# A change to a kernel

A Trainium2 kernel in raw Bass. Each change is traced through the code before it is run; then its result is given, and at the end why.

## The inputs

From the reference program:

~~~python
kernel_name = 'mk_adj_ffn_d1_adj_256_57b0e8'
~~~

The reference program's inputs, by name, type and shape:

~~~text
x: float32 [128, 128, 256]
adj: float32 [128, 128, 128]
L0_gnn_W: float32 [256, 256]
L0_gnn_a: float32 [512, 1]
L0_ffn_Wr: float32 [256, 8]
L0_ffn_br: float32 [8]
L0_ffn_W1: float32 [8, 256, 256]
L0_ffn_b1: float32 [8, 256]
L0_ffn_g1: float32 [8, 256]
L0_ffn_be1: float32 [8, 256]
L0_ffn_m1: float32 [8, 256]
L0_ffn_v1: float32 [8, 256]
L0_ffn_W2: float32 [8, 256, 256]
L0_ffn_b2: float32 [8, 256]
L0_ffn_g2: float32 [8, 256]
L0_ffn_be2: float32 [8, 256]
L0_ffn_m2: float32 [8, 256]
L0_ffn_v2: float32 [8, 256]
L0_ffn_Wo: float32 [8, 256, 256]
L0_ffn_bo: float32 [8, 256]
~~~

## The kernel

This version passes the check below. Parts that the changes do not touch are left out, as marked.

~~~python
from contextlib import ExitStack
import concourse.bass as bass
from concourse import mybir
F32 = mybir.dt.float32
F32R = mybir.dt.float32r
ALU = mybir.AluOpType
ACT = mybir.ActivationFunctionType
AX_X = mybir.AxisListType.X
P = 128
LN_EPS = 1e-5
ADJ_EPS = 1e-6
BN_EPS = 1e-3
SLOPE = 0.2
def wait(eng, sem, value):
    if isinstance(value, int) and value <= 0:
        return
    eng.wait_ge(sem, value)
def adj_ffn(nc, x, adj, gnn_w, gnn_a, wr, br, w1, b1, g1, be1, m1, v1, w2, b2, g2, be2, m2, v2, wo, bo, out):
    B, N, D = x.shape
    E = wr.shape[1]
    C = D // P
    GB = 4
    T = GB * N
    G = B // GB
    HB = GB // 2
    EC = E * C
    H = T // 2
    Q = 7
# ... lines 29 to 32 left out
    x1_dram = nc.dram_tensor("x1_scratch", (G, P, GB * D), F32, kind="Internal").ap()
    with ExitStack() as ctx:
        def sb(name, shape, dt=F32, stack=ctx):
            return stack.enter_context(nc.sbuf_tensor(name, shape, dt))
        def sem(name, stack=ctx):
            return stack.enter_context(nc.semaphore(name))
# ... lines 39 to 66 left out
        ps_wide = ctx.enter_context(nc.psum_tensor("ps_wide", [P, 2 * C, T], F32))
# ... lines 68 to 82 left out
        X_GROUPS = ((0, 3), (3, 5), (5, 7))
        B11, T1, B21, T2, T4, T3, B22, B12 = range(Q + 1)
        def load_x1(sp, t):
            wait(sp, xT_ready, t)
            sp.dma_start(x1t[:, :, :].rearrange("p b d -> p (b d)"), x1_dram[t]).then_inc(x1_loaded, 16)
        def tile_normalise(dve, t):
            dve.wait_ge(x1_loaded, 16 * (t + 1))
            for b4 in range(GB):
                last = nc.vector.tensor_scalar(x1t[:, b4, :], x1t[:, b4, :], mean_all[:, t, b4:b4 + 1],
                                               rstd_all[:, t, b4:b4 + 1], ALU.subtract, ALU.mult)
            last.then_inc(xn_ready, 1)
        def tile_transpose(pe, t, ps_x):
            pe.wait_ge(xn_ready, t + 1)
            for c in range(C):
                for b4 in range(GB):
                    last = nc.tensor.transpose(ps_x[:, c, b4 * N:(b4 + 1) * N], x1t[:, b4, c * P:(c + 1) * P],
                                               ident[:, :])
            last.then_inc(xT_ready, 1)
        def tile_copy(act, t, ps_x):
            act.wait_ge(xT_ready, t + 1)
            wait(act, xqlo_done, 3 * t)
            for c, (first, step) in enumerate(((B11, B12 - B11), (B21, B22 - B21))):
                last = nc.scalar.activation(xs[:, first:first + step + 1:step, :],
                                            ps_x[:, c, :].rearrange("p (t n) -> p t n", n=H), ACT.Copy)
            last.then_inc(xs_copied, 1)
        def tile_sums(pool, t):
            pool.wait_ge(xs_copied, t + 1)
            nc.gpsimd.tensor_tensor(xs[:, T1, :], xs[:, B12, :], xs[:, B11, :], ALU.subtract).then_inc(xs_sum, 1)
            nc.gpsimd.tensor_tensor(xs[:, T3, :], xs[:, B22, :], xs[:, B12, :], ALU.subtract).then_inc(xs_sum, 1)
            pool.wait_ge(xs_sum, 4 * t + 2)
            nc.gpsimd.tensor_tensor(xs[:, T2, :], xs[:, B22, :], xs[:, T1, :], ALU.subtract).then_inc(xs_sum, 1)
            pool.wait_ge(xs_sum, 4 * t + 3)
            nc.gpsimd.tensor_tensor(xs[:, T4, :], xs[:, B21, :], xs[:, T2, :], ALU.subtract).then_inc(xs_sum, 1)
        def tile_high(act, t, group):
            act.wait_ge(xs_sum, 4 * (t + 1))
            q = slice(*X_GROUPS[group])
            nc.scalar.activation(xq_hi[:, q, :], xs[:, q, :], ACT.Copy).then_inc(xqhi_done, 1)
        def tile_low(dve, t, group):
            dve.wait_ge(xqhi_done, 3 * t + group + 1)
            q = slice(*X_GROUPS[group])
            nc.vector.tensor_tensor(xq_lo[:, q, :], xs[:, q, :], xq_hi[:, q, :].bitcast(F32),
                                    ALU.subtract).then_inc(xqlo_done, 1)
        def product(acc_ps, i, src_hi, src_lo, m, start, stop):
            cols = slice(m * P, (m + 1) * P)
            terms = [(w, s, c) for c in range(C) for w, s in ((w_hi, src_hi), (w_hi, src_lo), (w_lo, src_hi))]
            for n, (w, s, c) in enumerate(terms):
                mm = nc.tensor.matmul(acc_ps, w[:, i, c, cols], s[:, c, :], start=start and n == 0,
                                      stop=stop and n == len(terms) - 1)
            return mm
        def add_group(g):
            p = g % 2
            for b4 in range(GB):
                last = nc.vector.scalar_tensor_tensor(out=acc[:, b4, :], in0=x1[p][:, b4, :],
                                                      scalar=rstd_all[:, g, b4:b4 + 1], in1=acc[:, b4, :],
                                                      op0=ALU.mult, op1=ALU.add)
            last.then_inc(acc_done, 1)
        with ExitStack() as sa:
            def sba(name, shape, dt=F32):
                return sb(name, shape, dt, sa)
            def ps(name, shape):
                return sa.enter_context(nc.psum_tensor(name, shape, F32))
# ... lines 144 to 236 left out
            N_SMALL = 2 * 5 + 3
            K0, K1, K2 = 3, 3 + E, G // 2 - 1
            assert K2 - K1 == E // 2
            def num(g):
                return 2 * g[0] + g[1]
            def ago(g, n):
                q = g[1] - n
                return (g[0] + q // 2, q % 2)
            def exists(g):
                return not isinstance(g[0], int) or 0 <= num(g) < G
            def over_groups(eng, step):
                for i in range(-2, 2 * K0):
                    step((i // 2, i % 2), 0)
                for layer, (low, high) in ((1, (K0, K1)), (2, (K1, K2))):
                    with eng.Fori(low, high) as k:
                        step((k, 0), layer)
                        step((k, 1), layer)
                for i in range(2 * K2, G + 2):
                    step((i // 2, i % 2), 0)
            def is_step(g, n):
                return isinstance(g[0], int) and num(g) == n
            BN_STEP = 0
            ps_x0 = ps_l2
            def second(g):
                return 2 * (g[0] - K1) + g[1]
# ... lines 262 to 264 left out
                def load_x(g):
                    p = g[1]
                    wait(sp, xn_done, num(g) - 1)
                    sp.dma_start(x_sb[p][:, :, :], x_g[num(g)]).then_inc(x_loaded[p], 16)
# ... lines 269 to 319 left out
            def _(pool):
# ... lines 321 to 359 left out
                def step(g, layer):
# ... lines 361 to 371 left out
                    t = ago(g, 3)
                    if exists(t) and not is_step(t, G - 1):
                        p = t[1]
                        pool.wait_ge(stats2_done, num(t) + 1)
# ... lines 376 to 382 left out
                        pool.wait_ge(rstd2_done, num(t) + 1)
                    if exists(t) and not is_step(t, G - 2) and not is_step(t, G - 1):
                        wait(pool, acc_high_done, num(t))
                        nc.gpsimd.tensor_tensor(x1s_high[:, :, :], x1[p][:, HB:, :],
# ... lines 387 to 427 left out
                def normalise(g):
                    p = g[1]
                    act.wait_ge(nb1_done, num(g) + 1)
                    wait(act, xnT_ready, num(g))
                    for b4 in range(GB):
                        last = nc.scalar.activation(xn[:, b4, :], x_sb[p][:, b4, :], ACT.Identity,
                                                    bias=nb1[p][:, b4:b4 + 1], scale=rstd1[p][:, b4:b4 + 1])
                    last.then_inc(xn_done, 1)
# ... lines 436 to 491 left out
            def _(dve):
                def stats_1(g, b4):
                    if b4 == 0:
                        wait(dve, stats1_done, num(g))
                        dve.wait_ge(x_loaded[g[1]], 16 * (g[0] + 1))
                    part = nc.vector.bn_stats(st1[:, b4, :], x_sb[g[1]][:, b4, :])
                    if b4 == GB - 1:
                        part.then_inc(bnst1, 1)
                def stats_2(g, b4):
                    if b4 == 0:
                        wait(dve, stats2_done, num(g))
                        dve.wait_ge(x1_done, num(g) + 1)
                    part = nc.vector.bn_stats(st2[:, b4, :], x1[g[1]][:, b4, :])
                    if b4 == GB - 1:
                        part.then_inc(bnst2, 1)
                def aggregate_1(g):
                    for b4 in range(GB):
                        last = nc.vector.bn_aggr(mv1[g[1]][:, b4, :], st1[:, b4, :])
                    last.then_inc(stats1_done, 1)
                def aggregate_2(g):
                    for b4 in range(GB):
                        last = nc.vector.bn_aggr(mv2[g[1]][:, b4, :], st2[:, b4, :])
                    last.then_inc(stats2_done, 1)
                def step(g, layer):
# ... lines 516 to 519 left out
                    def stats_part(b4):
                        if exists(nxt):
                            stats_1(nxt, b4)
# ... lines 523 to 566 left out
                    if exists(b):
# ... lines 568 to 581 left out
                        last.then_inc(x1_done, 1)
                    with_stats = exists(b) and not is_step(b, G - 1)
                    if exists(a):
                        dve.wait_ge(e_done, num(a) + 1)
# ... lines 586 to 633 left out
                def project(g, graphs):
                    for b4 in graphs:
                        for c in range(C):
                            mm = nc.tensor.matmul(ps_wide[:, b4, 0:D + 2], xnT[:, c, b4 * N:(b4 + 1) * N],
                                                  gw[:, c, :], start=(c == 0), stop=(c == C - 1))
                    return mm
# ... lines 640 to 675 left out
                                last.then_inc(h_low_ready, 1)
                        last.then_inc(h_ready, 1)
                    if exists(g):
                        project(g, range(GB // 2, GB)).then_inc(wh_ready, 1)
                    if exists(nxt):
                        pe.wait_ge(xn_done, num(nxt) + 1)
                        wait(pe, xnT_copied, num(nxt))
                        for c in range(C):
                            wait(pe, (x1_low_done, x1_done)[c], num(b) + 1)
                            for b4 in range(GB):
                                last = nc.tensor.transpose(ps_xT[:, c, b4 * N:(b4 + 1) * N],
                                                           xn[:, b4, c * P:(c + 1) * P], ident[:, :])
                        last.then_inc(xnT_ready, 1)
                    if is_step(g, BN_STEP - 1):
                        pe.wait_ge(small_loaded, 16 * N_SMALL)
                        for r in range(10):
                            last = nc.tensor.transpose(ps_bn[:, r, :], bn_rows[:, r // 5, r % 5, :],
                                                       ident[0:EC, 0:EC])
                        last.then_inc(bn_T, 1)
                over_groups(pe, step)
        with ExitStack() as sbk:
            def sbb(name, shape, dt=F32):
                return sb(name, shape, dt, sbk)
            def psb(name, shape):
                return sbk.enter_context(nc.psum_tensor(name, shape, F32))
            last_ve = sbb("last_ve", [P, GB])
            mean_rstd = sbb("mean_rstd", [P, G, GB])
            feat_sum = sbb("feat_sum", [P, D])
            mean_sum = sbb("mean_sum", [P, 1])
            feat = sbb("feat", [P, D])
            featT = sbb("featT", [P, C, P])
            logits = sbb("logits", [P, E])
            neg_max = sbb("neg_max", [P, 1])
            e_w = sbb("e_w", [P, E])
            e_sum = sbb("e_sum", [P, 1])
            e_rinv = sbb("e_rinv", [P, 1])
            w_node = sbb("w_node", [P, E])
            w_nodeT = sbb("w_nodeT", [E, P])
            bias_out = sbb("bias_out", [P, D])
            v = sbb("v", [P, 3, H])
            z = sbb("z", [P, C, T])
            h1_hi = sbb("h1_hi", [P, C, T], F32R)
            h1_lo = sbb("h1_lo", [P, C, T], F32R)
            h2w = h2
            h2_hi = [sbb(f"h2_hi{i}", [P, C, T], F32R) for i in range(2)]
            h2_lo = [sbb(f"h2_lo{i}", [P, C, T], F32R) for i in range(2)]
            wo_hi = sbb("wo_hi", [P, E, C, D], F32R)
            wo_lo = sbb("wo_lo", [P, E, C, D], F32R)
            ps_y = psb("ps_y", [P, GB, D])
            ps_t = psb("ps_t", [P, C * T])
            ps_t_x = ps_t[:, :].rearrange("p (c n) -> p c n", c=C)
            def semb(name):
                return sem(name, sbk)
            w3_loaded = [semb(f"w3_loaded{i}") for i in range(2)]
            w3_hi_done = semb("w3_hi_done")
            w3_done = semb("w3_done")
            last_ve_done = semb("last_ve_done")
            last_rstd_done = semb("last_rstd_done")
            mean_rstd_done = semb("mean_rstd_done")
            feat_sum_done = semb("feat_sum_done")
            feat_done = semb("feat_done")
            featT_ready = semb("featT_ready")
            featT_copied = semb("featT_copied")
            logits_ready = semb("logits_ready")
            logits_done = semb("logits_done")
            neg_max_done = semb("neg_max_done")
            e_w_done = semb("e_w_done")
            e_sum_done = semb("e_sum_done")
            e_rinv_done = semb("e_rinv_done")
            w_node_done = semb("w_node_done")
            w_rows_ready = semb("w_rows_ready")
            w_bc_done = semb("w_bc_done")
            w_nodeT_ready = semb("w_nodeT_ready")
            w_nodeT_copied = semb("w_nodeT_copied")
            bias_ready = semb("bias_ready")
            bias_out_done = semb("bias_out_done")
            p1_done = semb("p1_done")
            p2_done = semb("p2_done")
            p4_done = semb("p4_done")
            p7_done = semb("p7_done")
            p3_done = semb("p3_done")
            v1_done = semb("v1_done")
            v2_done = semb("v2_done")
            v3_done = semb("v3_done")
            z2_done = semb("z2_done")
            z1_done = semb("z1_done")
            hi1_done = semb("hi1_done")
            lo1_done = semb("lo1_done")
            l2_done = semb("l2_done")
            r2_done = semb("r2_done")
            m2_done = semb("m2_done")
            hi2_done = semb("hi2_done")
            lo2_done = semb("lo2_done")
            l3_done = semb("l3_done")
            res_loaded_b = semb("res_loaded_b")
            resb_done = semb("resb_done")
            out_done = semb("out_done")
            out_stored = semb("out_stored")
            UNITS = E * G
            LEAD = 3
            def unit(t, n):
                return (t + n // E, n % E)
            def uno(u):
                return E * u[0] + u[1]
            def exists_unit(u):
                return not isinstance(u[0], int) or 0 <= uno(u) < UNITS
            def over_tiles(eng, step):
                for n in range(LEAD + 1):
                    step(0, n)
                for n in range(LEAD + 1, LEAD + 1 + E):
                    step(0, n)
                with eng.Fori(1, G - 1) as t:
                    for n in range(LEAD + 1, LEAD + 1 + E):
                        step(t, n)
                for n in range(LEAD + 1, LEAD + 1 + E):
                    step(G - 1, n)
            def starts(u, n):
                return isinstance(u[0], int) and uno(u) == n
            block = sbk.enter_context(nc.Block())
            @block.sync
            def _(sp):
                for p in range(2):
                    sp.wait_ge(x1_stored[p], 16 * (G // 2))
                def body(t, last):
                    if not last:
                        load_x1(sp, t + 1)
                    if isinstance(t, int) and t == 0:
                        for e in range(E):
                            wait(sp, w3_done, e - 1)
                            sp.dma_start(w_half[e % 2].rearrange("p (c n) -> p c n", c=C),
                                         wo[e].rearrange("(c p) n -> p c n", p=P)).then_inc(w3_loaded[e % 2], 16)
                        sp.wait_ge(feat_sum_done, 1)
                    wait(sp, out_stored, 16 * t)
                    sp.dma_start(resb[:, :, :].rearrange("p b d -> p (b d)"), x1_dram[t]).then_inc(res_loaded_b, 16)
                    sp.wait_ge(out_done, 2 * (t + 1))
                    sp.dma_start(out_g[t], resb[:, :, :]).then_inc(out_stored, 16)
                body(0, False)
                with sp.Fori(1, G - 1) as t:
                    body(t, False)
                body(G - 1, True)
                sp.wait_ge(out_stored, 16 * G)
            @block.gpsimd
            def _(pool):
                p = (G - 1) % 2
                pool.wait_ge(last_stats_done, 1)
                nc.gpsimd.tensor_tensor(last_ve[:, :], last_mv[:, :, 1], eps_cols[:, :], ALU.add).then_inc(last_ve_done, 1)
                nc.gpsimd.tensor_tensor(mean_all[:, G - 1, :], last_mv[:, :, 0], ones_cols[:, :], ALU.mult)
                pool.wait_ge(last_ve_done, 1)
                nc.gpsimd.tensor_tensor(rstd_all[:, G - 1, :], last_ve[:, :], minus_half[:, 0:GB],
                                        ALU.pow).then_inc(last_rstd_done, 1)
                pool.wait_ge(last_rstd_done, 1)
                nc.gpsimd.tensor_tensor(mean_rstd[:, :, :], mean_all[:, :, :], rstd_all[:, :, :],
                                        ALU.mult).then_inc(mean_rstd_done, 1)
                for e in range(E):
                    pool.wait_ge(w3_hi_done, e + 1)
                    nc.gpsimd.tensor_tensor(wo_lo[:, e, :, :].rearrange("p c n -> p (c n)"), w_half[e % 2],
                                            wo_hi[:, e, :, :].rearrange("p c n -> p (c n)").bitcast(F32),
                                            ALU.subtract).then_inc(w3_done, 1)
                pool.wait_ge(bias_out_done, 1)
                def body(t, last):
                    pool.wait_ge(res_loaded_b, 16 * (t + 1))
                    nc.gpsimd.tensor_tensor(resb[:, :, :], resb[:, :, :],
                                            bias_out[:, None, :].to_broadcast([P, GB, D]),
                                            ALU.add).then_inc(resb_done, 1)
                    if not last:
                        tile_sums(pool, t + 1)
                body(0, False)
                with pool.Fori(1, G - 1) as t:
                    body(t, False)
                body(G - 1, True)
            @block.scalar
            def _(act):
                def high_1(u):
                    act.wait_ge(z1_done, uno(u) + 1)
                    act.wait_ge(z2_done, uno(u) + 1)
                    wait(act, l2_done, C * uno(u))
                    nc.scalar.activation(h1_hi[:, :, :], z[:, :, :], ACT.Relu).then_inc(hi1_done, 1)
                def copy_sum(u, slot, m, done):
                    cols = slice(C * u[1] + m, C * u[1] + m + 1)
                    nc.scalar.activation(v[:, slot, :], ps_l1[:, 0, 0:H], ACT.Identity, bias=bn_cols[:, 1, cols],
                                         scale=bn_cols[:, 0, cols]).then_inc(done, 1)
                def relu_2(u, m):
                    act.wait_ge(l2_done, C * uno(u) + m + 1)
                    if m == 0:
                        wait(act, lo2_done, uno(u))
                    cols = slice(C * u[1] + m, C * u[1] + m + 1)
                    nc.scalar.activation(h2[:, m, :], ps_l2[:, m, :], ACT.Relu, bias=bn_cols[:, 3, cols],
                                         scale=bn_cols[:, 2, cols]).then_inc(r2_done, 1)
                def high_2(u):
                    act.wait_ge(m2_done, uno(u) + 1)
                    wait(act, l3_done, 2 * (uno(u) - 1))
                    nc.scalar.activation(h2_hi[u[1] % 2][:, :, :], h2w[:, :, :], ACT.Copy).then_inc(hi2_done, 1)
                def step(t, n):
                    new, prev, old = unit(t, n), unit(t, n - 1), unit(t, n - 2)
                    if exists_unit(prev):
                        high_1(prev)
                    if starts(new, 2):
                        act.wait_ge(featT_ready, 1)
                        nc.scalar.activation(featT[:, :, :], ps_t[:, 0:D].rearrange("p (c n) -> p c n", c=C),
                                             ACT.Copy, scale=1.0 / B).then_inc(featT_copied, 1)
                    if exists_unit(new):
                        act.wait_ge(p1_done, uno(new) + 1)
                        wait(act, z1_done, uno(new))
                        copy_sum(new, 0, 0, v1_done)
                    if exists_unit(old):
                        relu_2(old, 1)
                    if new[1] == E - 1 and exists_unit(unit(t, n + 1)):
                        act.wait_ge(p2_done, uno(new) + 1)
                        tile_high(act, unit(t, n + 1)[0], 0)
                    if exists_unit(new):
                        act.wait_ge(p4_done, uno(new) + 1)
                        copy_sum(new, 1, 0, v2_done)
                    if starts(new, 2):
                        act.wait_ge(neg_max_done, 1)
                        nc.scalar.activation(e_w[:, :], logits[:, :], ACT.Exp, bias=neg_max[:, :]).then_inc(e_w_done, 1)
                        act.wait_ge(w_rows_ready, 1)
                        nc.scalar.activation(w_bc[:, :, :], ps_y[:, :, :].rearrange("p b (e n) -> p (b e) n", n=P),
                                             ACT.Copy).then_inc(w_bc_done, 1)
                        act.wait_ge(w_nodeT_ready, 1)
                        nc.scalar.activation(w_nodeT[:, :], ps_t[0:E, 0:P], ACT.Copy).then_inc(w_nodeT_copied, 1)
                    if exists_unit(old):
                        high_2(old)
                    if new[1] == E - 1 and exists_unit(unit(t, n + 1)):
                        tile_high(act, unit(t, n + 1)[0], 1)
                    if exists_unit(new):
                        act.wait_ge(p7_done, uno(new) + 1)
                        wait(act, z2_done, uno(new))
                        copy_sum(new, 2, 1, v3_done)
                    if starts(new, 2):
                        act.wait_ge(bias_ready, 1)
                        nc.scalar.activation(bias_out[:, :], ps_t[:, T:T + D], ACT.Copy).then_inc(bias_out_done, 1)
                    if exists_unit(prev):
                        relu_2(prev, 0)
                    if new[1] == E - 2 and exists_unit(unit(t, n + 2)):
                        tile_copy(act, unit(t, n + 2)[0], ps_t_x)
                    if new[1] == E - 1 and exists_unit(unit(t, n + 1)):
                        act.wait_ge(p3_done, uno(new) + 1)
                        tile_high(act, unit(t, n + 1)[0], 2)
                    if isinstance(new[0], int) and uno(new) < E // 2:
                        for e in range(2 * uno(new), 2 * uno(new) + 2):
                            act.wait_ge(w3_loaded[e % 2], 16 * (e // 2 + 1))
                            nc.scalar.activation(wo_hi[:, e, :, :].rearrange("p c n -> p (c n)"), w_half[e % 2],
                                                 ACT.Copy).then_inc(w3_hi_done, 1)
                over_tiles(act, step)
            @block.vector
            def _(dve):
                def sum_2(u):
                    e = u[1]
                    dve.wait_ge(v3_done, uno(u) + 1)
                    wait(dve, lo1_done, uno(u))
                    nc.vector.scalar_tensor_tensor(out=z[:, 1, :].rearrange("p (t n) -> p t n", n=H),
                                                   in0=ps_l1[:, :, H:T], scalar=bn_cols[:, 0, C * e + 1:C * e + 2],
                                                   in1=v[:, 2:3, :].to_broadcast([P, 2, H]), op0=ALU.mult,
                                                   op1=ALU.add).then_inc(z2_done, 1)
                def sum_1(u):
                    e = u[1]
                    dve.wait_ge(p3_done, uno(u) + 1)
                    dve.wait_ge(v2_done, uno(u) + 1)
                    nc.vector.scalar_tensor_tensor(out=z[:, 0, :], in0=ps_l1[:, 1, :],
                                                   scalar=bn_cols[:, 0, C * e:C * e + 1],
                                                   in1=v[:, 0:2, :].rearrange("p t n -> p (t n)"), op0=ALU.mult,
                                                   op1=ALU.add).then_inc(z1_done, 1)
                def low_1(u):
                    dve.wait_ge(hi1_done, uno(u) + 1)
                    nc.vector.scalar_tensor_tensor(out=h1_lo[:, :, :], in0=z[:, :, :], scalar=0.0,
                                                   in1=h1_hi[:, :, :].bitcast(F32), op0=ALU.max,
                                                   op1=ALU.subtract).then_inc(lo1_done, 1)
                def gate_2(u):
                    e = u[1]
                    dve.wait_ge(r2_done, C * (uno(u) + 1))
                    nc.vector.tensor_tensor(h2w[:, :, :].rearrange("p c (b n) -> p (c b) n", n=N),
                                            h2[:, :, :].rearrange("p c (b n) -> p (c b) n", n=N),
                                            w_bc[:, e:e + 1, :].to_broadcast([P, C * GB, N]),
                                            ALU.mult).then_inc(m2_done, 1)
                def low_2(u):
                    p = u[1] % 2
                    dve.wait_ge(hi2_done, uno(u) + 1)
                    nc.vector.tensor_tensor(h2_lo[p][:, :, :], h2w[:, :, :], h2_hi[p][:, :, :].bitcast(F32),
                                            ALU.subtract).then_inc(lo2_done, 1)
                def out_add(t, half):
                    g = slice(half * HB, (half + 1) * HB)
                    dve.wait_ge(l3_done, 2 * E * t + 2 * E - 1 + half)
                    dve.wait_ge(resb_done, t + 1)
                    nc.vector.tensor_tensor(resb[:, g, :], ps_y[:, g, :], resb[:, g, :],
                                            ALU.add).then_inc(out_done, 1)
                def feature_mean():
                    dve.wait_ge(acc_done, 1)
                    dve.wait_ge(last_rstd_done, 1)
                    add_group(G - 1)
                    dve.wait_ge(mean_rstd_done, 1)
                    nc.vector.reduce_sum(mean_sum[:, :], mean_rstd[:, :, :].rearrange("p g b -> p (g b)"), AX_X)
                    dve.wait_ge(acc_done, 2)
                    nc.vector.tensor_reduce(feat_sum[:, :], acc[:, :, :].rearrange("p b d -> p d b"), AX_X,
                                            ALU.add).then_inc(feat_sum_done, 1)
                    dve.wait_ge(feat_sum_done, 1)
                    nc.vector.tensor_scalar(feat[:, :], feat_sum[:, :], mean_sum[:, :], None,
                                            ALU.subtract).then_inc(feat_done, 1)
                def gate_softmax():
                    dve.wait_ge(logits_ready, 1)
                    nc.vector.tensor_tensor(logits[:, :], ps_t[:, T:T + E], br_sb[:, :],
                                            ALU.add).then_inc(logits_done, 1)
                    dve.wait_ge(logits_done, 1)
                    nc.vector.tensor_reduce(neg_max[:, :], logits[:, :], AX_X, ALU.max,
                                            negate=True).then_inc(neg_max_done, 1)
                    dve.wait_ge(e_w_done, 1)
                    nc.vector.reduce_sum(e_sum[:, :], e_w[:, :], AX_X).then_inc(e_sum_done, 1)
                    dve.wait_ge(e_sum_done, 1)
                    nc.vector.reciprocal(e_rinv[:, :], e_sum[:, :]).then_inc(e_rinv_done, 1)
                    dve.wait_ge(e_rinv_done, 1)
                    nc.vector.tensor_scalar(w_node[:, :], e_w[:, :], e_rinv[:, :], None,
                                            ALU.mult).then_inc(w_node_done, 1)
                def step(t, n):
                    new, prev, old = unit(t, n), unit(t, n - 1), unit(t, n - 2)
                    done = unit(t, n - LEAD)
                    if exists_unit(prev):
                        low_1(prev)
                    if starts(new, 1):
                        feature_mean()
                    if starts(new, 2):
                        gate_softmax()
                        dve.wait_ge(w_bc_done, 1)
                    if exists_unit(old):
                        gate_2(old)
                    if new[1] == E - 1 and exists_unit(unit(t, n + 1)):
                        tile_low(dve, unit(t, n + 1)[0], 0)
                    if done[1] == E - 1 and exists_unit(done):
                        out_add(done[0], 0)
                        out_add(done[0], 1)
                    if exists_unit(new):
                        sum_2(new)
                    if exists_unit(old):
                        low_2(old)
                    if new[1] == E - 1 and exists_unit(unit(t, n + 1)):
                        tile_low(dve, unit(t, n + 1)[0], 1)
                    if exists_unit(new):
                        sum_1(new)
                    if new[1] == E - 1 and exists_unit(unit(t, n + 1)):
                        tile_low(dve, unit(t, n + 1)[0], 2)
                    if new[1] == E - 4 and exists_unit(unit(t, n + 4)):
                        tile_normalise(dve, unit(t, n + 4)[0])
                over_tiles(dve, step)
            @block.tensor
            def _(pe):
                def strassen(out_ps, e, q, start, stop):
                    terms = ((wq_hi, xq_hi), (wq_lo, xq_hi), (wq_hi, xq_lo))
                    for n, (w, x) in enumerate(terms):
                        mm = nc.tensor.matmul(out_ps, w[:, e, q, :], x[:, q, :], start=start and n == 0,
                                              stop=stop and n == len(terms) - 1, skip_group_check=True)
                    return mm
                a_sum, a_p4 = ps_l1[:, 0, 0:H], ps_l1[:, 0, H:T]
                x_p2, x_p5 = ps_l1[:, 1, 0:H], ps_l1[:, 1, H:T]
                def layer_2(u, m):
                    product(ps_l2[:, m, :], u[1], h1_hi, h1_lo, m, True, True).then_inc(l2_done, 1)
                def layer_3(u, half):
                    e = u[1]
                    hi, lo = h2_hi[e % 2], h2_lo[e % 2]
                    per_bank = T // D
                    for b4 in range(half * HB, (half + 1) * HB):
                        cols = slice(b4 * N, (b4 + 1) * N)
                        terms = [(h, w, c) for c in range(C) for h, w in ((hi, wo_hi), (hi, wo_lo), (lo, wo_hi))]
                        for k, (h, w, c) in enumerate(terms):
                            mm = nc.tensor.matmul(ps_y[:, b4, :], h[:, c, cols], w[:, e, c, :],
                                                  start=(e == 0 and k == 0 and b4 % per_bank == 0),
                                                  stop=(e == E - 1 and k == len(terms) - 1
                                                        and b4 % per_bank == per_bank - 1))
                    mm.then_inc(l3_done, 1)
                def step(t, n):
                    new, prev, done = unit(t, n), unit(t, n - 1), unit(t, n - LEAD)
                    e, tile = new[1], new[0]
                    if exists_unit(new):
                        if e == 0:
                            pe.wait_ge(xqlo_done, 3 * tile + 1)
                        wait(pe, z2_done, uno(new))
                        strassen(a_sum, e, 0, True, False).then_inc(p1_done, 1)
                        wait(pe, z1_done, uno(new))
                        strassen(x_p5, e, 1, True, False)
                        strassen(x_p2, e, 2, False, False).then_inc(p2_done, 1)
                    if starts(new, 2):
                        pe.wait_ge(feat_done, 1)
                        for c in range(C):
                            last = nc.tensor.transpose(ps_t[:, c * P:(c + 1) * P], feat[:, c * P:(c + 1) * P],
                                                       ident[:, :])
                        last.then_inc(featT_ready, 1)
                        pe.wait_ge(featT_copied, 1)
                        for c in range(C):
                            last = nc.tensor.matmul(ps_t[:, T:T + E], featT[:, c, :], wr_sb[:, c, :],
                                                    start=(c == 0), stop=(c == C - 1))
                        last.then_inc(logits_ready, 1)
                    if exists_unit(done):
                        pe.wait_ge(lo2_done, uno(done) + 1)
                        if starts(done, done[1]) and uno(done) < E:
                            pe.wait_ge(w3_done, uno(done) + 1)
                        if done[1] == 0:
                            wait(pe, out_done, 2 * done[0])
                        if starts(done, 0):
                            pe.wait_ge(w_bc_done, 1)
                        layer_3(done, 0)
                    if exists_unit(new):
                        pe.wait_ge(v1_done, uno(new) + 1)
                        if e == 0:
                            pe.wait_ge(xqlo_done, 3 * tile + 2)
                        strassen(a_sum, e, 3, False, False)
                        strassen(a_p4, e, 4, False, False).then_inc(p4_done, 1)
                    if starts(new, 2):
                        pe.wait_ge(w_node_done, 1)
                        w_rows = ps_y[:, :, :].rearrange("p b (e n) -> p (b e) n", n=P)
                        for k in range(E):
                            last = nc.tensor.matmul(w_rows[:, k, :], w_node[:, k:k + 1].to_broadcast([P, P]),
                                                    ident[:, :], start=True, stop=True)
                        last.then_inc(w_rows_ready, 1)
                        nc.tensor.transpose(ps_t[0:E, 0:P], w_node[:, :], ident[:, :]).then_inc(w_nodeT_ready, 1)
                        pe.wait_ge(w_nodeT_copied, 1)
                        nc.tensor.matmul(ps_t[:, T:T + D], w_nodeT[:, :], bo_sb[:, :], start=True,
                                         stop=True).then_inc(bias_ready, 1)
                    if exists_unit(done):
                        layer_3(done, 1)
                    if exists_unit(new):
                        pe.wait_ge(v2_done, uno(new) + 1)
                        if e == 0:
                            pe.wait_ge(xqlo_done, 3 * tile + 3)
                        strassen(a_sum, e, 5, False, True).then_inc(p7_done, 1)
                    if exists_unit(prev):
                        pe.wait_ge(lo1_done, uno(prev) + 1)
                        wait(pe, r2_done, C * uno(prev))
                        layer_2(prev, 0)
                    if exists_unit(new):
                        pe.wait_ge(z2_done, uno(new) + 1)
                        strassen(x_p5, e, 6, False, True).then_inc(p3_done, 1)
                    if exists_unit(prev):
                        layer_2(prev, 1)
                    if e == E - 3 and exists_unit(unit(t, n + 3)):
                        wait(pe, xs_copied, unit(t, n + 3)[0])
                        if isinstance(tile, int) and tile == 0:
                            pe.wait_ge(bias_out_done, 1)
                        tile_transpose(pe, unit(t, n + 3)[0], ps_t_x)
                over_tiles(pe, step)
_INS = ["x", "adj", "L0_gnn_W", "L0_gnn_a", "L0_ffn_Wr", "L0_ffn_br", "L0_ffn_W1", "L0_ffn_b1", "L0_ffn_g1",
        "L0_ffn_be1", "L0_ffn_m1", "L0_ffn_v1", "L0_ffn_W2", "L0_ffn_b2", "L0_ffn_g2", "L0_ffn_be2", "L0_ffn_m2",
        "L0_ffn_v2", "L0_ffn_Wo", "L0_ffn_bo"]
def kernel(**inputs):
    import numpy as _np
    import concourse.bacc as _bacc
    from concourse.bass_utils import run_bass_kernel_spmd as _run
    nc = _bacc.Bacc("TRN2", target_bir_lowering=False, num_devices=1)
    arrays, args = {}, []
    for name in _INS:
        a = _np.ascontiguousarray(inputs[name])
        arrays[f"in_{name}"] = a
        args.append(nc.dram_tensor(f"in_{name}", a.shape, mybir.dt.from_np(a.dtype), kind="ExternalInput").ap())
    out = nc.dram_tensor("out_0", inputs["x"].shape, F32, kind="ExternalOutput").ap()
    adj_ffn(nc, *args, out)
    r = _run(nc, [arrays], core_ids=[0])
    return r.results[0]["out_0"]
~~~

## The check

Each version is built for the chip and then run in the instruction-level simulator with its race detector on. The run must end, and the outputs must be finite and agree with the reference within bounds. A version can fail by a data race, a semaphore race, a deadlock, NaN or inf, wrong values, a read of memory that it has not written, or a refusal by the build. The simulator fills memory that was never written with NaN and refuses most reads of bytes that still belong to an earlier tile.

## Change 1, to the kernel above

~~~diff
--- before.py
+++ after.py
@@ -877,8 +877,8 @@
                         act.wait_ge(p1_done, uno(new) + 1)
                         wait(act, z1_done, uno(new))
                         copy_sum(new, 0, 0, v1_done)
-                    if exists_unit(old):
-                        relu_2(old, 1)
+                    if exists_unit(old) and not starts(old, 0):
+                        high_2(old)
                     if new[1] == E - 1 and exists_unit(unit(t, n + 1)):
                         act.wait_ge(p2_done, uno(new) + 1)
                         tile_high(act, unit(t, n + 1)[0], 0)
@@ -893,8 +893,9 @@
                                              ACT.Copy).then_inc(w_bc_done, 1)
                         act.wait_ge(w_nodeT_ready, 1)
                         nc.scalar.activation(w_nodeT[:, :], ps_t[0:E, 0:P], ACT.Copy).then_inc(w_nodeT_copied, 1)
-                    if exists_unit(old):
                         high_2(old)
+                    if exists_unit(prev):
+                        relu_2(prev, 0)
                     if new[1] == E - 1 and exists_unit(unit(t, n + 1)):
                         tile_high(act, unit(t, n + 1)[0], 1)
                     if exists_unit(new):
@@ -905,7 +906,7 @@
                         act.wait_ge(bias_ready, 1)
                         nc.scalar.activation(bias_out[:, :], ps_t[:, T:T + D], ACT.Copy).then_inc(bias_out_done, 1)
                     if exists_unit(prev):
-                        relu_2(prev, 0)
+                        relu_2(prev, 1)
                     if new[1] == E - 2 and exists_unit(unit(t, n + 2)):
                         tile_copy(act, unit(t, n + 2)[0], ps_t_x)
                     if new[1] == E - 1 and exists_unit(unit(t, n + 1)):
@@ -996,21 +997,20 @@
                         dve.wait_ge(w_bc_done, 1)
                     if exists_unit(old):
                         gate_2(old)
+                        low_2(old)
                     if new[1] == E - 1 and exists_unit(unit(t, n + 1)):
                         tile_low(dve, unit(t, n + 1)[0], 0)
-                    if done[1] == E - 1 and exists_unit(done):
-                        out_add(done[0], 0)
-                        out_add(done[0], 1)
                     if exists_unit(new):
                         sum_2(new)
-                    if exists_unit(old):
-                        low_2(old)
                     if new[1] == E - 1 and exists_unit(unit(t, n + 1)):
                         tile_low(dve, unit(t, n + 1)[0], 1)
                     if exists_unit(new):
                         sum_1(new)
                     if new[1] == E - 1 and exists_unit(unit(t, n + 1)):
                         tile_low(dve, unit(t, n + 1)[0], 2)
+                    if done[1] == E - 1 and exists_unit(done):
+                        out_add(done[0], 0)
+                        out_add(done[0], 1)
                     if new[1] == E - 4 and exists_unit(unit(t, n + 4)):
                         tile_normalise(dve, unit(t, n + 4)[0])
                 over_tiles(dve, step)
@@ -1061,15 +1061,10 @@
                             last = nc.tensor.matmul(ps_t[:, T:T + E], featT[:, c, :], wr_sb[:, c, :],
                                                     start=(c == 0), stop=(c == C - 1))
                         last.then_inc(logits_ready, 1)
-                    if exists_unit(done):
-                        pe.wait_ge(lo2_done, uno(done) + 1)
-                        if starts(done, done[1]) and uno(done) < E:
-                            pe.wait_ge(w3_done, uno(done) + 1)
-                        if done[1] == 0:
-                            wait(pe, out_done, 2 * done[0])
-                        if starts(done, 0):
-                            pe.wait_ge(w_bc_done, 1)
-                        layer_3(done, 0)
+                    if exists_unit(prev):
+                        pe.wait_ge(lo1_done, uno(prev) + 1)
+                        wait(pe, r2_done, C * uno(prev))
+                        layer_2(prev, 0)
                     if exists_unit(new):
                         pe.wait_ge(v1_done, uno(new) + 1)
                         if e == 0:
@@ -1087,22 +1082,27 @@
                         pe.wait_ge(w_nodeT_copied, 1)
                         nc.tensor.matmul(ps_t[:, T:T + D], w_nodeT[:, :], bo_sb[:, :], start=True,
                                          stop=True).then_inc(bias_ready, 1)
-                    if exists_unit(done):
-                        layer_3(done, 1)
+                    if exists_unit(prev):
+                        layer_2(prev, 1)
                     if exists_unit(new):
                         pe.wait_ge(v2_done, uno(new) + 1)
                         if e == 0:
                             pe.wait_ge(xqlo_done, 3 * tile + 3)
                         strassen(a_sum, e, 5, False, True).then_inc(p7_done, 1)
-                    if exists_unit(prev):
-                        pe.wait_ge(lo1_done, uno(prev) + 1)
-                        wait(pe, r2_done, C * uno(prev))
-                        layer_2(prev, 0)
+                    if exists_unit(done):
+                        pe.wait_ge(lo2_done, uno(done) + 1)
+                        if starts(done, done[1]) and uno(done) < E:
+                            pe.wait_ge(w3_done, uno(done) + 1)
+                        if done[1] == 0:
+                            wait(pe, out_done, 2 * done[0])
+                        if starts(done, 0):
+                            pe.wait_ge(w_bc_done, 1)
+                        layer_3(done, 0)
                     if exists_unit(new):
                         pe.wait_ge(z2_done, uno(new) + 1)
                         strassen(x_p5, e, 6, False, True).then_inc(p3_done, 1)
-                    if exists_unit(prev):
-                        layer_2(prev, 1)
+                    if exists_unit(done):
+                        layer_3(done, 1)
                     if e == E - 3 and exists_unit(unit(t, n + 3)):
                         wait(pe, xs_copied, unit(t, n + 3)[0])
                         if isinstance(tile, int) and tile == 0:
~~~

### Trace

1. Hunks in order.
 - ACT: `relu_2(old, 1)` becomes `high_2(old)` guarded by `not starts(old, 0)` (h2_hi, hi2_done).
 - ACT: the old `if exists_unit(old):` goes, so the remaining `high_2(old)` falls inside `if starts(new, 2):`. `relu_2(prev, 0)` moves up to there (ps_l2, h2, r2_done).
 - ACT: `relu_2(prev, 1)` takes the later place.
 - DVE: `low_2(old)` directly follows `gate_2(old)`; both `out_add` follow `sum_1`/`tile_low 2`.
 - PE: `layer_2(prev, 0/1)` go before the P4 and P7 products; `layer_3(done, 0/1)` go after P7 and after P3 with their waits.

2. Sizes. w_bc is filled from ps_y seen as GB*D/P rows; with C = 2, E = 8, and `K2 - K1 == E // 2` gives G = 32. T = 512. ps_l2[:, m, :] is one 2 KiB bank; ps_y holds two b4 per bank.

3. Is `high_2` issued once per unit? Step n has old = n-2. Unit 0 is old at step 2: the first call is skipped and the one inside `starts(new, 2)` runs. Every later unit takes the first call, and `starts` is false for symbolic t. At the tail, `step(31, 9)` has old = 255 and takes the first call. One increment of hi2_done each.

4. Does step 2 deadlock? ACT: high_1(1) needs `l2_done` 2, from layer_2(0, both) in PE step 1. The featT copy releases logits on PE. PE then does layer_2(1, 0): lo1_done 2 comes from DVE's first call, and r2_done 2 from ACT step 1, which now issues both relu_2(0, ·). v1 is already copied, so P4 runs and ACT passes `p4_done`. The softmax exchange e_w, w_node, w_rows, w_bc follows. DVE passes `dve.wait_ge(w_bc_done, 1)`, does gate_2(0), then low_2(0) waits `hi2_done` 1. ACT copies w_nodeT, then high_2(0) meets `m2_done` 1. Had the early call not been skipped, ACT would block before w_bc; the guard removes that. relu_2(1, 0) then needs lo2_done 1, which low_2(0) supplies.

5. Middle step, n = 20. ACT high_2(18) waits m2_done 19: DVE low_1(19), then gate_2(18) with r2_done 38, from relu_2(18, ·) at ACT step 19. It also waits `l3_done` 2*17 = 34, that is units 0..16 finished; layer_3(16) is PE step 19's done unit. All come from earlier queue positions. DVE low_2(18) then releases relu_2(19, 0), whose l2_done 39 comes from PE's early layer_2(19, 0). PE waits v2, P7, lo2_done for done 17 (DVE step 19), then z2_done from sum_2(20), which needs only v3. The cycle is open.

6. Is h2 overwritten while read? relu_2(prev, 0) waits `lo2_done` of prev, so low_2(old) is complete, and through hi2_done and m2_done also high_2 and gate_2. relu_2(prev, 1) has no wait of its own on lo2, but sits behind that wait in the same ACT queue. low_2's read of gate_2's output is covered by `hi2_done`, raised only after m2_done.

7. Could PSUM collide? layer_2(prev, 0) waits `r2_done` C*prev, so both earlier reads are over; while ACT reads bank m=0, PE writes bank m=1, another bank. In ps_l1, each a_sum step still waits v1_done or v2_done, and x_p5's last product waits z2_done, so no reader shares the bank. The Trainium skill's PSUM page requires guarding by bank and quadrant; these waits do that. ps_y accumulates per half in its own bank, with the same start flags and unit order.

8. Does the later `out_add` stall anything? At new = (t+1, 2), done = (t, 7); out_add waits l3_done 16t+15 and 16t+16. PE reaches layer_3(done, 1) after z2_done of sum_2(new), which precedes out_add on DVE. The next step's layer_3 with done[1] == 0 waits `out_done` 2*done[0]: it is met, and protects ps_y. SP loads the next x1 tile before normalise at new e = 4 of that tile, after out_done; order kept.

9. The tile work at e = 7: tile_high 0 still follows `p2_done`, tile_high 1 follows the p4 wait, tile_high 2 follows p3. tile_low 0 waits xqhi_done, issued after high_2(old); low_2(old) needs only that high_2. No cycle.

10. h1: high_1(prev) waits l2_done C*prev, so layer_2(old) has read h1; low_1 follows hi1_done. Tail: step(31, 8) has layer_2(255, ·), step(31, 10) layer_3(255), then both out_adds; l3_done ends at 512.

11. The allocation of h2 is left out. The early relu_2(0, 1) follows relu_2(0, 0) in step 1, which was already there and writes the neighbouring half; nothing printed shows a conflict. The riskiest access is that relu write of h2, closed by `wait(act, lo2_done, uno(u))`. No fault was found; the forecast is a pass.

Verdict before the run: it passes the check (chance of passing: 88 in 100).

### Result

The version passed the check. It also gave the right result on a Trainium2 chip.

## Why change 1 passed

A near version deadlocked:

~~~text
DeadlockException: Deadlock detected!
simulate(): machine quiescent with 41 timeline(s) still parked — deadlock:
  core 0 I-2635: parked on SemWait { wait: SyncWait { sync_type: semaphore, id: 214, ant_name: Some("out_done"), wait_mode: sem_ge_imm, wait_value: Some(2), wait_reg: None }, receive_overhead_ns: 0 }
  core 0 I-2713: parked on SemWait { wait: SyncWait { sync_type: semaphore, id: 212, ant_name: Some("res_loaded_b"), wait_mode: sem_ge_reg, wait_value: None, wait_reg: Some("Pool_tmp_2710") }, receive_overhead_ns: 35 }
[cut]
~~~

From that version to this one:

~~~diff
--- before.py
+++ after.py
@@ -1001,7 +1001,4 @@
                     if new[1] == E - 1 and exists_unit(unit(t, n + 1)):
                         tile_low(dve, unit(t, n + 1)[0], 0)
-                    if done[1] == E - 1 and exists_unit(done):
-                        out_add(done[0], 0)
-                        out_add(done[0], 1)
                     if exists_unit(new):
                         sum_2(new)
@@ -1012,4 +1009,7 @@
                     if new[1] == E - 1 and exists_unit(unit(t, n + 1)):
                         tile_low(dve, unit(t, n + 1)[0], 2)
+                    if done[1] == E - 1 and exists_unit(done):
+                        out_add(done[0], 0)
+                        out_add(done[0], 1)
                     if new[1] == E - 4 and exists_unit(unit(t, n + 4)):
                         tile_normalise(dve, unit(t, n + 4)[0])
~~~

The easiest place to break is the two `out_add` calls, because this change also moves `layer_3(done, 1)` on PE to below `pe.wait_ge(z2_done, uno(new) + 1)`. Only `sum_2(new)` raises that semaphore, and it runs on DVE. `out_add(done[0], 1)` waits for `2 * E * t + 2 * E - 1 + half`, that is, for `layer_3(done, 1)`. Since DVE runs in queue order, `sum_2(new)` must precede it, and the new place after `tile_low(dve, unit(t, n + 1)[0], 2)` ensures that.

The near version left both calls above `sum_2`. At new unit 10 (done 7, tile 0), DVE waits for `l3_done` 16. PE's matmuls for that sit behind `z2_done` 11, and the `sum_2(10)` that would raise it sits behind DVE's wait. This is a cycle.

The message fits: `out_done` parked at immediate 2 is likely SP's `sp.wait_ge(out_done, 2 * (t + 1))` in `body(0, False)`. The register wait on `res_loaded_b` is likely Pool's in the loop, waiting for a load SP never issues. The message is cut here, and the lines shown do not include the DVE and PE pair.

In the original kernel the early calls were safe because `layer_3(done, 1)` stood before the P7 product, ahead of the `z2_done` wait. The rule, queue order plus waits, comes from the code. The chip's right result was reported separately from the simulator's pass.

The trace in hindsight. The forecast was right. Step 8 decided it: `layer_3(done, 1)` comes after the `z2_done` wait met by `sum_2(new)`, "which precedes out_add on DVE".

Step 5 is false in "which needs only v3": `sum_2` also has `wait(dve, lo1_done, uno(u))`, 20 for unit 20, met earlier on DVE. Step 7 is false in "each a_sum step still waits v1_done or v2_done": the first waits `wait(pe, z2_done, uno(new))`. Step 8 is false in "new e = 4 of that tile": `tile_normalise(dve, unit(t, n + 4)[0])` runs at e = 4 of the tile before.

Step 11 rested on the unprinted `h2` allocation; the pass shows no conflict from the earlier `relu_2(0, 1)`.

To carry over. When a matmul group moves below a wait on another engine's semaphore, check that no consumer of that group stands, on that other engine's queue, ahead of the instruction that raises the semaphore.
